# A change to a kernel

A Trainium2 kernel in raw Bass. Each change is traced through the code before it is run; then its result is given, and at the end why.

## The inputs

The reference program's inputs, by name, type and shape:

~~~text
x: float32 [512, 512]
src: int32 [16384]
dst: int32 [16384]
edge_type_4: int32 [16384]
edge_weight: float32 [16384]
L0_gnn_W: float32 [512, 512]
L0_gnn_b: float32 [512]
L0_gnn_diffusion_weights: float32 [4]
L1_gnn_W_self: float32 [512, 512]
L1_gnn_b_self: float32 [512]
L1_gnn_W_rel: float32 [4, 512, 512]
L1_gnn_b_rel: float32 [4, 512]
L1_gnn_ln1_g: float32 [512]
L1_gnn_ln1_b: float32 [512]
L1_gnn_ln2_g: float32 [512]
L1_gnn_ln2_b: float32 [512]
L1_gnn_W_ffn1: float32 [512, 1024]
L1_gnn_b_ffn1: float32 [1024]
L1_gnn_W_ffn2: float32 [1024, 512]
L1_gnn_b_ffn2: float32 [512]
L2_gnn_weight: float32 [512, 512]
L2_gnn_bias: float32 [512]
L3_gnn_Wl1: float32 [512, 512]
L3_gnn_bl1: float32 [512]
L3_gnn_Wr1: float32 [512, 512]
L3_gnn_Wl2: float32 [512, 512]
L3_gnn_bl2: float32 [512]
L3_gnn_Wr2: float32 [512, 512]
~~~

## The kernel

This version passes the check below. Parts that the changes do not touch are left out, as marked.

~~~python
from contextlib import ExitStack
import concourse.bass as bass
from concourse import mybir
F32 = mybir.dt.float32
F32R = mybir.dt.float32r
BF16 = mybir.dt.bfloat16
F16 = mybir.dt.float16
I32 = mybir.dt.int32
ALU = mybir.AluOpType
ACT = mybir.ActivationFunctionType
AX = mybir.AxisListType
PE, DVE = mybir.EngineType.PE, mybir.EngineType.DVE
P = 128
N = 512
D = 512
E = 16384
R = 4
NT = N // P
KT = D // P
# ... lines 20 to 25 left out
COLS = DB + TAIL
# ... lines 27 to 34 left out
OUT_R = R + 1
# ... lines 36 to 38 left out
HOPS = 3
HALF = N // 2
PRODUCTS = 7
STEPS = 8
SUMS = 4
GROUPS = 4
RELS = R + 1
AHEAD = 3
ADDS = 8
assert N == D and E % P == 0 and CH == P and NT * R * WIDE <= P and NT * OUT_R * COLS <= 512
def gnn_program(nc, x_in, src_in, dst_in, typ_in, wgt_in, w0_in, b0_in, dw_in, wself_in, bself_in, wrel_in, brel_in,
                g1_in, be1_in, g2_in, be2_in, wf1_in, bf1_in, wf2_in, bf2_in, w2_in, b2_in,
                wl1_in, bl1_in, wr1_in, wl2_in, bl2_in, wr2_in, out):
    with ExitStack() as keep:
        def sem(name):
            return keep.enter_context(nc.semaphore(name))
# ... lines 55 to 60 left out
        banks = keep.enter_context(nc.psum_tensor("bank", [P, 8, 512], F32))
# ... lines 62 to 71 left out
        h_t = sb("h_t", [P, KT, N], F32)
        with ExitStack() as between:
            spare = between.enter_context(nc.sbuf_tensor("spare", [P, 3 * NT * N], F32))
# ... lines 75 to 78 left out
        with ExitStack() as between:
            own_out = between.enter_context(nc.sbuf_tensor("own_out", [P, NT, D], F32))
# ... lines 81 to 84 left out
        b0 = sb("b0", [P, D], F32)
        dw = sb("dw", [P, HOPS + 1], F32)
        dw_sum = sb("dw_sum", [P, 1], F32)
        b0_loaded, dw_loaded, acc_ready = sem("b0_loaded"), sem("dw_loaded"), sem("acc_ready")
        steps_summed = sem("steps_summed")
        built, early_kept, late_kept = sem("built"), sem("early_kept"), sem("late_kept")
        proj_out, hi_ready, lo_ready, sym_ready = sem("proj_out"), sem("hi_ready"), sem("lo_ready"), sem("sym_ready")
        block = keep.enter_context(nc.Block())
        tails, block_out = build_matrices(nc, sem, sb, block, wall, x, ident, ones, eye, eps, slow_flag, load_flag, banks, psum, slots, h, h_t,
                       both_ways, bias, inv_cnt, hi[0], lo[0], cnt_b, b0, dw, dw_sum, b0_loaded, dw_loaded, acc_ready, steps_summed, built, early_kept, late_kept,
                       proj_out, hi_ready, lo_ready, sym_ready, x_in, src_in, dst_in, typ_in, wgt_in, w0_in, b0_in)
        run_blocks(nc, sem, block, wall, tails, late_kept, block_out, x, ident, ones, eye, eps, load_flag, psum, slots, h, h_t, spare, adj, cnt_r, own_out, both_ways, bias,
# ... lines 97 to 100 left out
def build_matrices(nc, sem, sb, block, wall, x, ident, ones, eye, eps, slow_flag, load_flag, banks, psum, slots, h, h_t,
# ... lines 102 to 118 left out
    if True:
# ... lines 120 to 125 left out
        iota_i, zeros = in_both(I32, N), in_both(BF16, N)
# ... lines 127 to 133 left out
        in_slots = carver(8 * KT * D, slots[:].rearrange("p a n -> p (a n)"))
# ... lines 135 to 138 left out
        in_slow = carver(8 * KT * D, slots[:].rearrange("p a n -> p (a n)"))
        slow_src, slow_key, slow_iota = in_slow(BF16, N), in_slow(BF16, 1 + V, N), in_slow(F16, R, N)
        slow_src_t, slow_key_t, slow_parts = in_slow(F32, CH), in_slow(F32, CH), in_slow(F32, V, CH)
        dst_loaded, src_loaded, typ_loaded, wgt_loaded = (sem(f"{n}_loaded") for n in ("dst", "src", "typ", "wgt"))
# ... lines 143 to 150 stand in the diff
        var_ready, std_ready, shift_ready, h_ready = sem("var0_ready"), sem("std0_ready"), sem("shift0_ready"), sem("h0_ready")
        t_ready, t_out, proj_ready = sem("h0_t_ready"), sem("h0_t_out"), sem("proj_ready")
# ... lines 153 to 170 left out
        def _(sp):
# ... lines 172 to 175 left out
            sp.dma_start(w0[:, 0:KT // 2, :], halves[0]).then_inc(w0_loaded[0], 16)
            sp.dma_start(x[:, 1, :], x_in[P:2 * P, :]).then_inc(x_loaded[1], 16)
            sp.dma_start(w0[:, KT // 2:KT, :], halves[1]).then_inc(w0_loaded[1], 16)
            for t in range(2, NT):
                sp.dma_start(x[:, t, :], x_in[t * P:(t + 1) * P, :]).then_inc(x_loaded[t], 16)
# ... lines 181 to 189 stand in the diff
                      allow_small_or_imprecise_dtypes=True).then_inc(const_ready, 1)
            pool.memset(eps[:], EPS).then_inc(const_ready, 1)
# ... lines 192 to 198 stand in the diff
                               pattern=[[-1, 2 * N - P]], channel_multiplier=1).then_inc(eye_set, 1)
        @block.scalar
        def _(act):
            act.dma_start(e_int[:, 1, :], src_in.rearrange(chunked, e=P)).then_inc(src_loaded, 16)
            act.dma_start(e_int[:, 2, :], typ_in.rearrange(chunked, e=P)).then_inc(typ_loaded, 16)
            act.wait_ge(const_ready, 2)
            act.activation(eps_root, eps[:], ACT.Sqrt)
            def empty(t):
                act.wait_ge(t_ready, t + 1)
                act.activation(h_t[:, :, t * P:(t + 1) * P], t_bank[t % 2].rearrange("p (k n) -> p k n", k=KT),
                               ACT.Copy).then_inc(t_out, 1)
            def keep_projection(m):
                act.wait_ge(proj_ready, m + 1)
                act.activation(hi0[:, m, :], proj_bank[m], ACT.Copy).then_inc(hi_ready, 1)
                act.activation(h[:, m, :], proj_bank[m], ACT.Copy).then_inc(proj_out, 1)
# ... lines 214 to 216 left out
            def normalise(t):
                act.wait_ge(shift_ready, t + 1)
                act.activation(h[:, t, :], x[:, t, :], ACT.Relu, bias=shift[:, t:t + 1], scale=rstd[:, t:t + 1])\
                    .then_inc(h_ready, 1)
            root(0)
            act.wait_ge(keys_t_ready, 1)
            act.activation(keys_t, keys_bank[:, 0:3 * P].rearrange("p (a c) -> p a c", a=3), ACT.Copy).then_inc(keys_out, 1)
# ... lines 224 to 239 left out
            def keep_block(b):
                act.wait_ge(chunk_done, closes(b) + 1)
                act.activation(wall[:, :, :, b * DB:(b + 1) * DB].rearrange("p r t d -> p t r d"),
                               block_of(b)[:, :, :, 0:DB], ACT.Copy).then_inc(block_out, 1)
                if b == NB - 1:
                    return
                act.activation(tails[:, :, :, b, :].rearrange("p r t d -> p t r d"),
                               block_of(b)[:, :, :, DB:COLS], ACT.Copy).then_inc(block_out, 1)
# ... lines 248 to 255 left out
        def _(dve):
            links = [0]
            def link(*steps):
                for ins in steps:
                    links[0] += 1
                    ins.then_inc(chain_sem, 1)
                dve.wait_ge(chain_sem, links[0])
# ... lines 263 to 272 left out
            base, bank_of, col_of = e_int[:, 0, 0:1], base_i[:, 1:2], base_i[:, 2:3]
# ... lines 274 to 286 left out
            dve.wait_ge(const_ready, 1)
# ... lines 288 to 308 left out
            dve.wait_ge(const_ready, 4)
# ... lines 310 to 369 left out
            def split_projection(m):
                dve.wait_ge(proj_out, m + 1)
                dve.tensor_tensor(lo0[:, m, :], h[:, m, :], hi0[:, m, :].bitcast(F32), ALU.subtract).then_inc(lo_ready, 1)
            at_branch = links[0]
            with dve.If_eq(slow, 0):
                types = chunks(keys_t[:, 2, :], 0, slice(0, CH // 2)).unsqueeze(2).broadcast_to([P, CH // 2, R, 2])
                kinds = pair_iota[:, 0:R, :].unsqueeze(1).broadcast_to([P, CH // 2, R, 2])
                dve.tensor_tensor(typ_hot, types, kinds, ALU.is_equal).then_inc(typ_set, 1)
                count_hot(0, WHOLE)
                moments(2)
                dve.wait_ge(typ_set, 1)
                for v in range(V):
                    by = chunks(parts[:, v, :], 0, slice(0, CH // 2)).unsqueeze(2).broadcast_to([P, CH // 2, R, 2])
                    dve.tensor_tensor(typ_wgt[:, v], typ_hot, by, ALU.mult).then_inc(typ_set, 1)
# ... lines 384 to 389 left out
                dve.wait_ge(typ_set, 1 + V)
# ... lines 391 to 397 left out
                link(add_tails(FULL_TAILS, NB // 4 * 3 - FULL_TAILS, slice(R, OUT_R)))
                keep_early_counts()
                split_projection(0)
                link(add_tails(NB // 4 * 3, 5, slice(R, OUT_R)))
                dve.tensor_copy(cnt_b[:, :, last][:, :, 0:P - 2 * DB], wall[:, R, :, N - P:N - 2 * DB]).then_inc(late_kept, 1)
                keep_last_counts()
            with dve.If_ne(slow, 0):
# ... lines 405 to 407 left out
                moments(3)
# ... lines 409 to 415 stand in the diff
                dve.wait_ge(parts_ready, 1)
                link(dve.tensor_copy(slow_parts, parts))
                dve.wait_ge(slow_t_ready, 2)
                link(dve.tensor_copy(slow_src_t, keys_bank[:, 0:P]))
                link(dve.tensor_copy(slow_key_t, keys_bank[:, P:2 * P]))
# ... lines 421 to 441 left out
                link(dve.memset(tails, 0.0))
# ... lines 443 to 445 left out
            dve.wait_ge(eye_set, 2)
        @block.tensor
        def _(pe):
# ... lines 449 to 455 stand in the diff
            for i in range(3):
# ... lines 457 to 462 left out
            pe.wait_ge(const_ready, 3)
# ... lines 464 to 466 left out
            def fill_h(t):
                pe.wait_ge(h_ready, t + 1)
                if t >= 2:
                    pe.wait_ge(t_out, t - 1)
                for k in range(KT):
                    ins = pe.transpose(t_bank[t % 2][:, k * P:(k + 1) * P], h[:, t, k * P:(k + 1) * P], ident[:])
                ins.then_inc(t_ready, 1)
# ... lines 474 to 481 left out
            for m in range(NT):
                pe.wait_ge(t_out, m + 1)
                for k in range(KT):
                    if m == 0 and k % (KT // 2) == 0:
                        pe.wait_ge(w0_loaded[k // (KT // 2)], 16)
# ... lines 487 to 502 left out
            def chunk(c, at):
                s, a, j = c // G % RING, c % G // 2, c % 2
                place = flat[:, bass.ds(at, NT * OUT_R * COLS)].rearrange("p (h r d) -> p h r d", h=NT, r=OUT_R)
# ... lines 506 to 556 left out
            def tile(t):
                return slice(t * P, (t + 1) * P)
# ... lines 559 to 562 left out
            pe.wait_ge(eye_set, 2)
# ... lines 564 to 578 left out
H_REL, H_FFN, H_SAGE1, H_SAGE2 = range(4)
FFN_TILES = [2, 0, 3, 1]
FILLS = [(what, t) for what in (H_REL, H_FFN, H_SAGE1, H_SAGE2) for t in (FFN_TILES if what == H_FFN else range(NT))]
B = 32
QB = P // B
def use_of(what, t):
    return FILLS.index((what, t))
def ffn_place(t):
    return FFN_TILES.index(t)
def run_blocks(nc, sem, block, wall, tails, late_kept, block_out, x, ident, ones, eye, eps, load_flag, psum, slots, h, h_t, spare, adj, cnt_r, own_out, both_ways, bias,
               inv_cnt, hi, lo, b0, dw, dw_sum, b0_loaded, dw_loaded, acc_ready, steps_summed, built, proj_out, hi_ready, lo_ready, sym_ready, dw_in, wself_in, bself_in, wrel_in, brel_in,
               g1_in, be1_in, g2_in, be2_in, wf1_in, bf1_in, wf2_in, bf2_in, w2_in, b2_in,
               wl1_in, bl1_in, wr1_in, wl2_in, bl2_in, wr2_in, out):
    with ExitStack() as ctx:
        def sb(name, shape, dt):
            return ctx.enter_context(nc.sbuf_tensor(name, shape, dt))
        def place(n, k=KT):
            return slots[:, n:n + k // KT, :].rearrange("p a (k n) -> p (a k) n", k=KT)
        wself, wrel = place(1), [place(2 + r) for r in range(R)]
        side = [slice(0, HALF), slice(HALF, N)]
        pair = [slice(0, 2), slice(2, NT)]
        in_spare = spare[:].rearrange("p (a k n) -> p a k n", k=2, n=HALF)
# ... lines 601 to 607 stand in the diff
        wf1 = spare[:, 0:KT * F1].rearrange("p (k n) -> p k n", k=KT)
        wf2 = place(4, GT)
        hid = place(6, GT)
        w2 = spare[:, KT * N:2 * KT * N].rearrange("p (k n) -> p k n", k=KT)
        P1, P2, P6, P7, P5, P4, P3 = range(PRODUCTS)
        SAGE_ORDER = [[P1, P2, P6, P7, P5, P4, P3], [P1, P6, P2, P7, P5, P4, P3]]
# ... lines 614 to 619 left out
        narrow = [row[:, side[i]].rearrange("p (k n) -> p k n", k=2) for row in (b0[:], both_ways[:, 0, :], both_ways[:, 1, :]) for i in range(2)]
# ... lines 621 to 648 left out
        dw_inv = sb("dw_inv", [P, HOPS, NT], F32)
# ... lines 650 to 655 left out
        rel_weight, rel_bias, rel_out = [wself] + wrel, [bself] + brel, [own_out[:]] + msg
# ... lines 657 to 665 left out
        TO_REL, MID, OUT_FFN, TO_GCN, TO_SAGE = range(5)
        NORMS = 5
# ... lines 668 to 670 left out
        h_ready = [sem(f"h_ready{n}") for n in range(NORMS)]
        t_ready, t_out = sem("t_ready"), sem("t_out")
        counts_kept, cnt_add, cnt_ready, cnt_t_ready, adj_ready = sem("counts_kept"), sem("cnt_add"), sem("cnt_ready"), sem("cnt_t_ready"), sem("adj_ready")
        inv_row_ready, deg_ready, deg_root_ready, wgt_deg_ready, wgt_deg_out = (
# ... lines 675 to 680 stand in the diff
            sem("msg_ready"), sem("msg_out"), sem("agg_ready"), sem("agg_out"))
        up_ready, up_out, up_sum, up_s_ready = sem("up_ready"), sem("up_out"), sem("up_sum"), sem("up_s_ready")
        down_ready, down_out = sem("down_ready"), sem("down_out")
        gcn_hi, last_lo, gcn_lo, near_ready, even_near_out, odd_near_out, gcn_ready, gcn_out = (
            sem("gcn_hi"), sem("last_lo"), sem("gcn_lo"), sem("near_ready"), sem("even_near_out"), sem("odd_near_out"), sem("gcn_ready"), sem("gcn_out"))
# ... lines 686 to 689 left out
        turned = [sem(f"turned{q}") for q in range(4)]
        chain_sem = sem("run_chain")
        main, t_bank, cnt_bank, misc_bank = psum[0:4], psum[4:6], psum[6], psum[7]
        hop_bank = [None, psum[4:8], psum[0:4], psum[4:8]]
        deg_bank = psum[6]
        gcn_bank = [psum[6], psum[7], psum[0], psum[1]]
# ... lines 696 to 723 left out
        def _(sp):
# ... lines 725 to 753 left out
            sp.dma_start(w2, tiled(w2_in)).then_inc(w2_loaded, 16)
# ... lines 755 to 758 left out
            sp.dma_start(out[N - P:N, side[0]], x[:, NT - 1, side[0]]).then_inc(out_stored, 16)
            sp.wait_ge(out_stored, 16 * (NT + 1))
        @block.gpsimd
        def _(pool):
# ... lines 763 to 774 left out
            def combine_messages(r):
# ... lines 776 to 779 left out
                pool.wait_ge(agg_msg_ready, SUMS * r + 1)
                pool.tensor_tensor(t2, b22, t1, ALU.subtract).then_inc(agg_msg_ready, 1)
                pool.tensor_tensor(b12, b22, b12, ALU.subtract).then_inc(agg_msg_ready, 1)
                pool.wait_ge(agg_msg_ready, SUMS * r + 2)
# ... lines 784 to 796 left out
            pool.wait_ge(acc_ready, NT)
# ... lines 798 to 801 left out
                pool.dma_start(wgt_sum[:], wall[:, r], accum_op=ALU.add).then_inc(wgt_add, 16)
# ... lines 803 to 808 stand in the diff
            pool.wait_ge(hop_ready, HOPS * NT)
# ... lines 810 to 841 left out
            def combine_own(layer):
# ... lines 843 to 845 left out
                pool.wait_ge(turned[wl], KT)
                pool.wait_ge(turned[wr], KT)
# ... lines 848 to 858 left out
            def base(layer, p):
# ... lines 860 to 877 left out
            def split_scaled(t):
                pool.wait_ge(gcn_hi, t + 1)
                pool.wait_ge(h_ready[TO_GCN], t + 1)
# ... lines 881 to 886 left out
            for t in range(NT):
                pool.wait_ge(h_ready[TO_SAGE], t + 1)
# ... lines 889 to 896 left out
        def _(act):
# ... lines 898 to 900 left out
            def root_by_degree(t):
                act.wait_ge(var_ready[TO_GCN], t + 1)
                act.activation(std[:, t:t + 1], mean_var[:, t, 1:2], ACT.Sqrt, bias=eps_deg[:, t:t + 1], scale=out_deg[:, t:t + 1])\
                    .then_inc(std_ready[TO_GCN], 1)
            def norm_relu(n, t):
                act.wait_ge(shift_ready[n], t + 1)
                act.activation(h[:, t, :], x[:, t, :], ACT.Relu, bias=shift[:, t:t + 1], scale=rstd[:, t:t + 1])\
                    .then_inc(h_ready[n], 1)
            def empty(use, to, how=ACT.Copy):
# ... lines 910 to 912 left out
            def empty_h(what, t):
                empty(use_of(what, t), h_t[:, :, t * P:(t + 1) * P], ACT.Relu if what == H_SAGE2 else ACT.Copy)
            act.wait_ge(steps_summed, 1)
            act.wait_ge(b0_loaded, 16)
            act.activation(b0[:], b0[:], ACT.Copy, scale=dw_sum[:]).then_inc(bias_weighed, 1)
            act.wait_ge(inv_row_ready, 1)
            for i in range(1, HOPS):
                for m in range(NT):
# ... lines 921 to 926 stand in the diff
                empty_h(H_REL, t)
            act.wait_ge(own_added, 16)
            act.wait_ge(built, 2)
            for t in range(NT):
                act.activation(cnt_r[:, t, :], count[t], ACT.Copy).then_inc(counts_kept, 1)
            def empty_ffn(t):
                at = ffn_place(t)
                empty(use_of(H_FFN, t), h_t[:, :, at * P:(at + 1) * P])
            def keep_up(i):
                act.wait_ge(up_ready, i + 1)
                act.activation(hid[:, NT + i, side[0]], first_bank[i][:, side[0]], ACT.Copy).then_inc(up_out, 1)
            def bend_first(i):
                act.wait_ge(up_ready, NT + i + 1)
                act.activation(hid[:, i, side[0]], first_bank[i][:, side[0]], ACT.Gelu, bias=bf1[:, i:i + 1]).then_inc(up_out, 1)
            def bend_rest(i):
                act.wait_ge(up_sum, up_sums(i, 4))
                act.activation(hid[:, i, side[1]], hid[:, i, side[1]], ACT.Gelu, bias=bf1[:, i:i + 1]).then_inc(up_out, 1)
# ... lines 944 to 964 left out
            def adjacency(t):
                act.wait_ge(cnt_t_ready, t + 1)
                act.activation(adj[:, t, :], (misc_bank if t % 2 else cnt_bank)[:], ACT.Copy).then_inc(adj_ready, 1)
# ... lines 968 to 978 left out
            def keep_near(k):
                act.wait_ge(near_ready, k + 1)
                act.activation(h_t[:, k, :], main[k][:], ACT.Copy).then_inc(even_near_out, 1)
            keep_near(0)
            keep_near(2)
            def keep_first(layer, p):
                act.wait_ge(sage_ready[layer], made(p, P1))
                act.activation(sage_rows[p][0], sage_bank[p][0][:], ACT.Copy).then_inc(first_kept, 1)
            def keep_upper(layer, p):
                act.wait_ge(sage_ready[layer], made(p, P2))
                act.activation(hi[layer][:, 2 * p, :], sage_bank[p][0][:], ACT.Copy).then_inc(out_hi, 1)
            def keep_lower(layer, p):
                act.wait_ge(lower_out, 2 * layer + p + 1)
                act.activation(hi[layer][:, 2 * p + 1, :], sage_rows[p][3], ACT.Copy).then_inc(out_hi, 1)
            root(TO_SAGE, 0)
            norm_relu(TO_SAGE, 0)
# ... lines 995 to 1002 stand in the diff
            norm_relu(TO_SAGE, 3)
            for layer in range(2):
                what = (H_SAGE1, H_SAGE2)[layer]
                if layer == 1:
                    empty_h(what, 0)
                    empty_h(what, 1)
                    keep_first(1, 0)
                empty_h(what, 2)
                keep_upper(layer, 0)
                empty_h(what, 3)
# ... lines 1013 to 1017 left out
            act.dma_start(out[N - P:N, side[1]], x[:, NT - 1, side[1]]).then_inc(out_stored, 16)
        @block.vector
        def _(dve):
            links = [0]
            def link(ins):
                links[0] += 1
                ins.then_inc(chain_sem, 1)
                dve.wait_ge(chain_sem, links[0])
# ... lines 1026 to 1045 left out
            def weigh_projection(m):
                dve.scalar_tensor_tensor(h[:, m, :], h[:, m, :], dw[:, 0:1], b0[:], ALU.mult, ALU.add).then_inc(acc_ready, 1)
# ... lines 1048 to 1051 left out
            link(dve.tensor_scalar(inv_row[:], row_sum[:], 1.0, None, ALU.max))
            dve.reciprocal(inv_row[:], inv_row[:]).then_inc(inv_row_ready, 1)
            dve.wait_ge(inv_row_ready, 1)
            for i in range(HOPS):
                link(dve.tensor_scalar(dw_inv[:, i, :], inv_row[:], dw[:, i + 1:i + 2], None, ALU.mult))
            dve.wait_ge(bias_weighed, 1)
# ... lines 1058 to 1064 stand in the diff
                for m in range(NT):
                    dve.wait_ge(hi_ready, i * NT + m + 1)
                    dve.scalar_tensor_tensor(lo[i % 2][:, m, :], hop_bank[i][m][:], inv_row[:, m:m + 1],
                                             hi[i % 2][:, m, :].bitcast(F32), ALU.mult, ALU.subtract).then_inc(lo_ready, 1)
                    if m > 0:
                        add_hop(i, m - 1)
                if i == 1:
                    add_hop(i, NT - 1)
            def rel_parts(q):
                return [bank[:].rearrange("p (k n) -> p k n", k=2) for bank in rel_bank[q]]
            def rel_sides(q):
                return [rel_bias[q][:, side[j]].unsqueeze(1).broadcast_to([P, 2, HALF]) for j in range(2)]
            def keep_right(q):
                dve.wait_ge(rel_rows_loaded, 16 * RELS)
                dve.wait_ge(msg_ready, rel_made(q, P1))
                dve.tensor_tensor(quarter(rel_out[q], 0, 1), rel_parts(q)[0], rel_sides(q)[1], ALU.add).then_inc(msg_out, 1)
# ... lines 1081 to 1096 stand in the diff
            dve.tensor_tensor(s1, a21, a22, ALU.add).then_inc(node_s_ready, 1)
            dve.wait_ge(node_s_ready, 1)
# ... lines 1099 to 1102 left out
            def weight_block(r, j, i):
                return wall[:, r, pair[i], side[j]]
            def sum_weights(r, n):
                a11, a12, a21, a22 = (weight_block(r, j, i) for j in range(2) for i in range(2))
                s1, s2, s4 = agg_s[r]
                if n == 0:
                    dve.wait_ge(wgt_add, 16 * (r + 1))
                else:
                    dve.wait_ge(agg_s_ready, SUMS * r + n)
                if n == 0:
                    ins = dve.tensor_tensor(s1, a21, a22, ALU.add)
                elif n == 1:
                    ins = dve.tensor_tensor(s2, s1, a11, ALU.subtract)
                elif n == 2:
                    ins = dve.tensor_tensor(a21, a11, a21, ALU.subtract)
# ... lines 1118 to 1136 stand in the diff
                dve.wait_ge(msg_ready, rel_made(q, P6))
                dve.wait_ge(msg_out, rel_step(q, 1))
                dve.tensor_tensor(c12, p6, c12, ALU.add).then_inc(msg_out, 1)
                sum_within(q, 1)
                dve.wait_ge(msg_ready, rel_made(q, P7))
                dve.wait_ge(msg_out, rel_step(q, 2))
                dve.tensor_tensor(c22, p74, c12, ALU.add).then_inc(msg_out, 1)
                sum_within(q, 2)
# ... lines 1145 to 1147 left out
                if q == RELS - 1:
                    dve.wait_ge(cnt_ready, 1)
# ... lines 1150 to 1155 stand in the diff
                dve.tensor_tensor(c21, c21, step, ALU.add).then_inc(msg_out, 1)
                dve.wait_ge(msg_ready, rel_made(q, P3))
                dve.tensor_tensor(c12, p53, c12, ALU.add).then_inc(msg_out, 1)
            dve.wait_ge(msg_ready, PRODUCTS * RELS)
            for n in range(SUMS):
                sum_weights(R - 1, n)
            dve.wait_ge(wgt_deg_ready, 1)
            link(dve.tensor_scalar(in_degs[:], deg_bank[:, 0:2 * NT], 1.0, None, ALU.max))
            dve.reciprocal(inv_degs[:], in_degs[:]).then_inc(wgt_deg_out, 1)
            def norm_ffn(t):
                moments(MID, t, h[:, t, :])
                affine_norm(MID, t, h[:, t, :], g1, be1, h[:, t, :]).then_inc(h_ready[MID], 1)
            def out_degrees():
                for t in range(NT):
                    ins = dve.scalar_tensor_tensor(linked[:, t, :], count[t], 0.0, eye_of(t), ALU.is_gt, ALU.add, accum_out=out_deg[:, t:t + 1])
                link(ins)
# ... lines 1172 to 1208 left out
            def turn(q, k):
                dve.wait_ge(sage_loaded[q], 16 * QB)
                raw = sage_raw[q].rearrange("p a n -> p (a n)").rearrange("p (o c t) -> p t o c", t=KT, c=B)
                dve.transpose(sage(q, k).rearrange("p (o c) -> p o c", c=B), raw[:, k]).then_inc(turned[q], 1)
            def upper_sum(i):
# ... lines 1214 to 1216 left out
                dve.tensor_tensor(first, up_bank[i % 2][0][:, side[0]], first, ALU.add).then_inc(up_sum, 1)
            def lower_sums(i):
# ... lines 1219 to 1221 left out
                dve.tensor_tensor(last, up_bank[i % 2][1][:, side[0]], first, ALU.add).then_inc(up_sum, 1)
                dve.wait_ge(up_sum, up_sums(i, 2))
                dve.tensor_tensor(last, up_bank[i % 2][2][:, side[0]], last, ALU.add).then_inc(up_sum, 1)
            def last_sums(i):
                first = hid[:, NT + i, side[0]]
                dve.wait_ge(up_ready, up_made(i, 4))
                dve.tensor_tensor(hid[:, i, side[1]], up_bank[i % 2][2][:, side[0]], first, ALU.add).then_inc(up_sum, 1)
                dve.wait_ge(up_ready, up_made(i, 5))
                dve.tensor_tensor(first, up_bank[i % 2][1][:, side[0]], first, ALU.add).then_inc(up_sum, 1)
# ... lines 1231 to 1264 left out
            for m in range(NT):
# ... lines 1266 to 1271 left out
                else:
                    for i, bank in enumerate((main[m], psum[4])):
                        dve.wait_ge(down_ready, m + i + 1)
                        dve.tensor_tensor(h[:, m, side[i]], bank[:, side[i]], h[:, m, side[i]], ALU.add).then_inc(down_out, 1)
# ... lines 1276 to 1285 left out
                link(dve.tensor_scalar(h[:, m, :], x[:, m, :], rstd[:, m:m + 1], shift[:, m:m + 1], ALU.mult, ALU.add))
# ... lines 1287 to 1289 left out
            for k in (1, 3):
                dve.wait_ge(near_ready, k + 1)
                dve.tensor_copy(h_t[:, k, :], main[k][:]).then_inc(odd_near_out, 1)
            for k in range(2, KT):
                turn(3, k)
            dve.wait_ge(inv_root_ready, 1)
            def sum_nodes(layer, p):
                a11, a12, a21, a22 = (h_t[:, pair[i], (2 * p + j) * P:(2 * p + j + 1) * P] for j in range(2) for i in range(2))
                s1, s2, s4 = sage_s[p]
                made_so_far = SUMS * (2 * layer + p)
                dve.wait_ge(t_out, use_of((H_SAGE1, H_SAGE2)[layer], 2 * p + 1) + 1)
                dve.tensor_tensor(s1, a21, a22, ALU.add).then_inc(sage_s_ready, 1)
                dve.wait_ge(sage_s_ready, made_so_far + 1)
                dve.tensor_tensor(s2, s1, a11, ALU.subtract).then_inc(sage_s_ready, 1)
                dve.tensor_tensor(a21, a11, a21, ALU.subtract).then_inc(sage_s_ready, 1)
# ... lines 1305 to 1318 stand in the diff
                dve.tensor_tensor(lo[layer][:, 2 * p, :], sage_bank[p][0][:], hi[layer][:, 2 * p, :].bitcast(F32), ALU.subtract)\
# ... lines 1320 to 1324 left out
            for layer in range(2):
                own = (h, x)[layer]
                if layer == 1:
                    sum_nodes(layer, 0)
                for p in range(2):
# ... lines 1330 to 1339 left out
                    dve.wait_ge(sage_ready[layer], made(p, P7))
# ... lines 1341 to 1365 left out
        def _(pe):
            slow = load_flag(pe, PE)
            def fill(use, blocks):
# ... lines 1369 to 1373 left out
            def fill_h(what, t, ready):
                pe.wait_ge(ready, (ffn_place(t) if what == H_FFN else t) + 1)
                spread = h[:, t, :].rearrange("p (c t) -> p t c", t=KT)
                fill(use_of(what, t), [spread[:, k] if what in (H_SAGE1, H_SAGE2) else h[:, t, k * P:(k + 1) * P] for k in range(KT)])
            def transposed(what, t):
                pe.wait_ge(t_out, use_of(what, t) + 1)
# ... lines 1380 to 1383 left out
            def tile(t):
                return slice(t * P, (t + 1) * P)
# ... lines 1386 to 1396 left out
            for i in range(1, HOPS + 1):
# ... lines 1398 to 1403 left out
                if i == HOPS:
                    pe.wait_ge(acc_ready, (i - 1) * NT)
# ... lines 1406 to 1409 left out
                for m, s in order:
# ... lines 1411 to 1414 left out
                    else:
                        pe.wait_ge(lo_ready, 1 if i == 1 else (i - 2) * NT + s + 2)
# ... lines 1417 to 1419 left out
                for m in range(2, NT):
                    for s in range(NT):
                        if (i, m, s) == (HOPS, NT - 1, 2):
                            fill_h(H_REL, 0, h_ready[TO_REL])
                        hop(m, s)
            a11, a12, a21, a22 = (quarter(h_t, j, i) for i in range(2) for j in range(2))
            s1, s2, s4 = node_s
            def half_product(bank, left, right, m, fresh):
                for k in range(2):
                    ins = pe.matmul(bank[:, m * HALF:(m + 1) * HALF], left[:, k, tile(m)], right[:, k, :],
# ... lines 1430 to 1437 left out
                    ins.then_inc(msg_ready, 1)
# ... lines 1439 to 1445 stand in the diff
            first_half(0, 0)
            first_half(1, 0)
            fill_h(H_REL, 1, h_ready[TO_REL])
# ... lines 1449 to 1453 left out
            fill_h(H_REL, 2, h_ready[TO_REL])
# ... lines 1455 to 1457 left out
            fill_h(H_REL, 3, h_ready[TO_REL])
            second(2)
            for q, n in REL_SEQ[2 * AHEAD:]:
# ... lines 1461 to 1463 left out
                if (q, n) == (RELS - 1, P1):
# ... lines 1465 to 1506 left out
            def agg_product(p, n, r):
                place = [(0, 0), (0, 1), (1, 0), (2, 1), (2, 0), (3, 0), (3, 1)][n]
# ... lines 1509 to 1519 left out
            for r in range(R):
                for n in range(PRODUCTS):
# ... lines 1522 to 1525 left out
                    if of_sums[n]:
                        pe.wait_ge(agg_s_ready, SUMS * r + of_sums[n])
                    if of_parts[n]:
                        pe.wait_ge(agg_msg_ready, SUMS * r + of_parts[n])
# ... lines 1530 to 1621 left out
            for q in range(NT):
                pe.wait_ge(adj_ready, NT + q + 1)
                if q < NT - 1:
                    pe.wait_ge(gcn_lo, q + 1)
                    for k in range(KT):
# ... lines 1627 to 1629 left out
                else:
                    pe.wait_ge(gcn_hi, NT)
                    for k in range(KT):
                        near(k, q, (hi,))
                    pe.wait_ge(last_lo, 1)
# ... lines 1635 to 1648 stand in the diff
                s1, s2, s4 = sage_s[p]
                t1, t2, t4 = sage_t[layer]
                left, right = {P1: (a11, b11), P2: (a12, b21), P6: (s2, t2), P7: (a21, b12), P5: (s1, t1), P4: (a22, t4), P3: (s4, b22)}[n]
                into = sage_bank[p][{P1: 0, P2: 0, P6: 1, P7: 2, P4: 2, P5: 3, P3: 3}[n]]
                for k in range(2):
# ... lines 1654 to 1659 stand in the diff
                for n in SAGE_ORDER[p]:
                    if (layer, p) == (0, 0) and n in (P6, P7, P5):
                        pe.wait_ge(gcn_out, 2 + (P6, P7, P5).index(n))
                    if n == P2:
                        pe.wait_ge(first_kept, so_far + 1)
                    elif n == P6:
                        pe.wait_ge(sage_s_ready, summed + 2)
                        pe.wait_ge(wide_t_ready, 2 * (SUMS * layer + 2))
                    elif n == P7:
                        pe.wait_ge(sage_s_ready, summed + 3)
                        pe.wait_ge(wide_t_ready, 2 * (SUMS * layer + 3))
                        if p == 1 and layer == 0:
                            pe.wait_ge(sage_sum, 1)
                    elif n == P4:
                        pe.wait_ge(sage_sum, 2 * so_far + 2)
                        pe.wait_ge(wide_t_ready, 2 * (SUMS * layer + 4))
                    elif n == P3:
                        pe.wait_ge(sage_s_ready, summed + 4)
# ... lines 1678 to 1686 stand in the diff
                        pe.wait_ge(out_lo, NT * layer + q + 1)
                    for part in (hi[layer], lo[layer]):
# ... lines 1689 to 1692 left out
            def means(layer, exact):
                for m in range(NT):
                    if m == 0:
                        pe.wait_ge(own_sum, 4 * layer + 2)
                    if (layer, m) == (1, NT - 1):
                        mean(layer, m, exact, main[m], side[0])
                        mean(layer, m, exact, psum[4], side[1])
                    else:
                        mean(layer, m, exact, main[m], slice(0, N))
                    if layer == 0 and m >= 2:
# ... lines 1703 to 1718 stand in the diff
                pe.wait_ge(sage_sum, 4 * layer + 4)
                pe.wait_ge(counts_kept, NT)
# ... lines 1721 to 1743 left out
~~~

## The check

Each version is built for the chip and then run in the instruction-level simulator with its race detector on. The run must end, and the outputs must be finite and agree with the reference within bounds. A version can fail by a data race, a semaphore race, a deadlock, NaN or inf, wrong values, a read of memory that it has not written, or a refusal by the build. The simulator fills memory that was never written with NaN and refuses most reads of bytes that still belong to an earlier tile. The race detector takes semaphore waits and drains, with what follows from them, as order. Queue order serves between TensorE's matmuls and transposes, except in the row-tile case below; on another engine it does not order a compute instruction's write after an earlier compute instruction's read, whatever the distance. It also counts as data races, when nothing orders them, two engines on one PSUM bank and 32-partition quadrant, reads included; two matmuls from different row tiles of one tiling mode into one bank and quadrant; and two Pool instructions in which different Q7 cores both read or both write the same 16 partitions, the cores being counted from each operand's start partition. A wait on an engine's compute instruction covers its earlier compute instructions. Most reads of SBUF or PSUM bytes last written under another tensor's name are refused, padding included.

## Change 1, to the kernel above

~~~diff
--- before.py
+++ after.py
@@ -143,8 +143,8 @@
         x_loaded = [sem(f"x{t}_loaded") for t in range(NT)]
         w0_loaded = [sem(f"w0{half}_loaded") for half in range(2)]
         const_set, ident_ready, const_ready = sem("const_set"), sem("ident_ready"), sem("const_ready")
-        zeros_set, typ_set = sem("zeros_set"), sem("typ_set")
-        eye_set, iota_ready = sem("eye_set"), sem("iota_ready")
+        typ_set = sem("typ_set")
+        eye_set = sem("eye_set")
         keys_ready, keys_t_ready, keys_out = sem("keys_ready"), sem("keys_t_ready"), sem("keys_out")
         plan_in, plan_t_ready, plan_ready = sem("plan_in"), sem("plan_t_ready"), sem("plan_ready")
         parts_ready, chain_sem = sem("parts_ready"), sem("build_chain")
@@ -181,9 +181,9 @@
             sp.dma_start(b0[:], b0_in.partition_broadcast(P)).then_inc(b0_loaded, 16)
         @block.gpsimd
         def _(pool):
-            pool.memset(zeros, 0.0).then_inc(zeros_set, 1)
+            pool.memset(zeros, 0.0).then_inc(const_set, 1)
             pool.memset(ident[:], 0.0).then_inc(const_set, 1)
-            pool.wait_ge(const_set, 1)
+            pool.wait_ge(const_set, 2)
             pool.affine_select(out=ident[:], in_=ident[:], compare_op=ALU.not_equal, fill=1.0, base=0,
                                pattern=[[-1, P]], channel_multiplier=1).then_inc(ident_ready, 1)
             pool.iota(due, pattern=[[0, 1]], base=0, channel_multiplier=PACE,
@@ -192,7 +192,7 @@
             pool.memset(ones[:], 1.0).then_inc(const_ready, 1)
             pool.iota(pair_iota, pattern=[[1, P], [0, 2]], base=0, channel_multiplier=0,
                       allow_small_or_imprecise_dtypes=True).then_inc(const_ready, 1)
-            pool.iota(iota_i, pattern=[[1, N]], base=0, channel_multiplier=0).then_inc(iota_ready, 1)
+            pool.iota(iota_i, pattern=[[1, N]], base=0, channel_multiplier=0).then_inc(const_ready, 1)
             pool.memset(eye[:], 0.0).then_inc(eye_set, 1)
             pool.wait_ge(eye_set, 1)
             pool.affine_select(out=eye[:], in_=eye[:], compare_op=ALU.not_equal, fill=1.0, base=N - P,
@@ -409,7 +409,7 @@
                 scale_and_shift(3)
                 dve.tensor_copy(e_f32[:, 0, :], src).then_inc(slow_in, 1)
                 dve.scalar_tensor_tensor(e_f32[:, 1, :], typ, float(N), dst, ALU.mult, ALU.add).then_inc(slow_in, 1)
-                dve.wait_ge(iota_ready, 1)
+                dve.wait_ge(const_ready, 5)
                 link(dve.tensor_copy(slow_iota[:, 0, :], iota_i))
                 for r in range(1, R):
                     link(dve.tensor_scalar(slow_iota[:, r, :], slow_iota[:, 0, :], float(r * N), None, ALU.add))
@@ -449,7 +449,7 @@
             def spin(n):
                 for _ in range(n):
                     pe.matmul(psum[7], zeros[:, 0:P], zeros, start=True, stop=True)
-            pe.wait_ge(zeros_set, 1)
+            pe.wait_ge(const_set, 1)
             spin(8)
             pe.wait_ge(ident_ready, 1)
             pe.wait_ge(keys_ready, 3)
@@ -601,7 +601,7 @@
         in_slot = slots[:, 0, :].rearrange("p (a k n) -> p a k n", k=2, n=HALF)
         rel_t = [[in_slot[:, i] for i in range(3)]] + [[in_spare[:, 3 * (r % 2) + i] for i in range(3)] for r in range(R)]
         node_s = [in_spare[:, 6 + i] for i in range(3)]
-        bias_step = b0[:, 0:HALF]
+        bias_step = [b0[:, 0:HALF], b0[:, HALF:N]]
         def quarter(of, rows, columns):
             return of[:, pair[rows], side[columns]]
         msg = [place(6), place(7), place(0), place(1)]
@@ -675,6 +675,7 @@
             sem("inv_row_ready"), sem("deg_ready"), sem("deg_root_ready"), sem("wgt_deg_ready"), sem("wgt_deg_out"))
         inv_root_ready = sem("inv_root_ready")
         hop_ready, bias_weighed = sem("hop_ready"), sem("bias_weighed")
+        last_scaled, last_added = sem("last_scaled"), sem("last_added")
         rel_t_ready, node_s_ready = sem("rel_t_ready"), sem("node_s_ready")
         agg_s_ready, agg_msg_ready = sem("agg_s_ready"), sem("agg_msg_ready")
         msg_ready, msg_out, agg_ready, agg_out = (
@@ -803,6 +804,9 @@
             pool.wait_ge(hop_ready, 2 * NT)
             pool.dma_start(wgt_sum[:], wall[:, 0]).then_inc(wgt_add, 16)
             pool.dma_start(cnt_sum[:], wall[:, R, 0:2, :]).then_inc(cnt_add, 16)
+            pool.wait_ge(last_scaled, 1)
+            pool.wait_ge(acc_ready, 2 * NT)
+            pool.tensor_tensor(h[:, NT - 1, :], h[:, NT - 1, :], b0[:], ALU.add).then_inc(last_added, 1)
             add_weights(1)
             pool.wait_ge(cnt_add, 16)
             pool.dma_start(cnt_sum[:], wall[:, R, 2:4, :], accum_op=ALU.add).then_inc(cnt_add, 16)
@@ -921,6 +925,9 @@
                     act.wait_ge(hop_ready, (i - 1) * NT + m + 1)
                     act.activation(hi[i % 2][:, m, :], hop_bank[i][m][:], ACT.Copy, scale=inv_row[:, m:m + 1])\
                         .then_inc(hi_ready, 1)
+            act.wait_ge(acc_ready, NT)
+            act.wait_ge(lo_ready, (HOPS - 1) * NT + 1)
+            act.activation(b0[:], hop_bank[HOPS - 1][NT - 1][:], ACT.Copy, scale=dw_inv[:, HOPS - 2, NT - 1:NT]).then_inc(last_scaled, 1)
             for t in range(NT):
                 root(TO_REL, t)
                 norm_relu(TO_REL, t)
@@ -995,8 +1002,8 @@
             root(TO_SAGE, 1)
             empty_h(H_SAGE1, 0)
             norm_relu(TO_SAGE, 1)
+            empty_h(H_SAGE1, 1)
             root(TO_SAGE, 2)
-            empty_h(H_SAGE1, 1)
             norm_relu(TO_SAGE, 2)
             keep_first(0, 0)
             root(TO_SAGE, 3)
@@ -1058,7 +1065,10 @@
             for m in range(NT):
                 weigh_projection(m)
             def add_hop(i, m):
-                dve.wait_ge(acc_ready, HOPS * NT + 1 if (i, m) == (HOPS, NT - 1) else (i - 1) * NT + m + 1)
+                if (i, m) == (HOPS, NT - 1):
+                    dve.wait_ge(last_added, 1)
+                else:
+                    dve.wait_ge(acc_ready, (i - 1) * NT + m + 1)
                 dve.scalar_tensor_tensor(h[:, m, :], hop_bank[i][m][:], dw_inv[:, i - 1, m:m + 1], h[:, m, :], ALU.mult, ALU.add)\
                     .then_inc(acc_ready, 1)
             for i in range(1, HOPS):
@@ -1081,16 +1091,18 @@
             for m in range(NT):
                 dve.wait_ge(hop_ready, (HOPS - 1) * NT + m + 1)
                 add_hop(HOPS, m)
-                dve.wait_ge(acc_ready, HOPS * NT + m + (0 if m == 0 else 1))
+                dve.wait_ge(acc_ready, HOPS * NT + m)
                 link(dve.scalar_tensor_tensor(x[:, m, :], h[:, m, :], 0.0, x[:, m, :], ALU.max, ALU.add))
                 moments(TO_REL, m, x[:, m, :])
                 scale_and_shift(TO_REL, m)
-                if m == 0:
-                    add_hop(HOPS - 1, NT - 1)
                 if m == 2:
                     keep_right(0)
                     keep_right(1)
             keep_right(2)
+            def make_step(q):
+                link(dve.tensor_tensor(bias_step[q % 2], rel_bias[q][:, side[0]], rel_bias[q][:, side[1]], ALU.subtract))
+            make_step(0)
+            make_step(1)
             a11, a12, a21, a22 = (quarter(h_t, j, i) for i in range(2) for j in range(2))
             s1, s2, s4 = node_s
             dve.wait_ge(t_out, use_of(H_REL, NT - 1) + 1)
@@ -1118,19 +1130,21 @@
                 else:
                     ins = dve.tensor_tensor(s4, a12, s2, ALU.subtract)
                 ins.then_inc(agg_s_ready, 1)
-            def sum_within(q, n):
-                if q >= 3:
-                    sum_weights(q - 2, n)
-                elif q == (0 if n == 0 else 1):
-                    sum_weights(0, n)
+            FIRST_SUMS = {(0, 4): 0, (1, 2): 1, (1, 3): 2, (2, 1): 3}
+            def sum_within(q, place):
+                if q >= AHEAD and place < SUMS:
+                    sum_weights(q - 2, place)
+                elif (q, place) in FIRST_SUMS:
+                    sum_weights(0, FIRST_SUMS[q, place])
             for q in range(RELS):
                 c11, c12, c21, c22 = (quarter(rel_out[q], i, j) for i in range(2) for j in range(2))
                 p16, p6, p74, p53 = rel_parts(q)
                 left, right = rel_sides(q)
-                step = bias_step.unsqueeze(1).broadcast_to([P, 2, HALF])
+                step = bias_step[q % 2].unsqueeze(1).broadcast_to([P, 2, HALF])
                 if q > 0:
                     dve.wait_ge(msg_out, rel_step(q - 1, STEPS))
-                link(dve.tensor_tensor(bias_step, rel_bias[q][:, side[0]], rel_bias[q][:, side[1]], ALU.subtract))
+                if q >= 2:
+                    make_step(q)
                 if q >= AHEAD:
                     keep_right(q)
                 sum_within(q, 0)
@@ -1150,6 +1164,7 @@
                 sum_within(q, 3)
                 dve.wait_ge(msg_ready, rel_made(q, P2))
                 dve.tensor_tensor(c11, p16, left, ALU.add).then_inc(msg_out, 1)
+                sum_within(q, 4)
                 dve.wait_ge(msg_ready, rel_made(q, P4))
                 dve.tensor_tensor(c21, p74, c12, ALU.add).then_inc(msg_out, 1)
                 dve.wait_ge(msg_out, rel_step(q, 6))
@@ -1305,14 +1320,14 @@
                 dve.wait_ge(sage_s_ready, made_so_far + 2)
                 dve.tensor_tensor(s4, a12, s2, ALU.subtract).then_inc(sage_s_ready, 1)
             for m in range(NT):
+                if m == NT - 1:
+                    sum_nodes(0, 0)
                 dve.wait_ge(gcn_ready, m + 1)
                 dve.wait_ge(gcn_biased, m + 1)
                 dve.scalar_tensor_tensor(x[:, m, :], gcn_bank[m][:], inv_root[:, m:m + 1], x[:, m, :], ALU.mult, ALU.add)\
                     .then_inc(gcn_out, 1)
                 dve.wait_ge(gcn_out, m + 1)
                 moments(TO_SAGE, m, x[:, m, :])
-                if m == NT - 1:
-                    sum_nodes(0, 0)
                 scale_and_shift(TO_SAGE, m)
             def split_upper(layer, p):
                 dve.wait_ge(out_hi, NT * layer + 2 * p + 1)
@@ -1439,7 +1454,7 @@
             def second(q):
                 pe.wait_ge(msg_out, rel_step(q, 1))
                 block_product(rel_bank[q][0], a12, quarter(rel_weight[q], 1, 0), False)
-            pe.wait_ge(acc_ready, HOPS * NT + 1)
+            pe.wait_ge(acc_ready, HOPS * NT - 1)
             for q in range(2):
                 pe.wait_ge(wrel_loaded[q], 16)
             transposed(H_REL, 0)
@@ -1635,14 +1650,6 @@
                     for k in range(KT):
                         near(k, q, (lo,))
             pe.wait_ge(w2_loaded, 16)
-            for m in range(NT):
-                for k in range(KT):
-                    if m == 0:
-                        pe.wait_ge(odd_near_out if k % 2 else even_near_out, k // 2 + 1)
-                    if (m, k) in ((2, 2), (3, 2)):
-                        fill_h(H_SAGE1, m - 2, h_ready[TO_SAGE])
-                    ins = pe.matmul(gcn_bank[m][:], h_t[:, k, tile(m)], w2[:, k, :], start=(k == 0), stop=(k == KT - 1))
-                ins.then_inc(gcn_ready, 1)
             def sage_product(layer, p, n):
                 a11, a12, a21, a22 = (h_t[:, pair[i], tile(2 * p + j)] for j in range(2) for i in range(2))
                 b11, b12, b21, b22 = (wall[:, q, pair[i], :] for i in range(2) for q in (2 * layer, 2 * layer + 1))
@@ -1654,6 +1661,21 @@
                     ins = pe.matmul(into[:], left[:, k, :], right[:, k, :], start=(n in (P1, P6, P7, P5) and k == 0), stop=False,
                                     skip_group_check=True)
                 ins.then_inc(sage_ready[layer], 1)
+            def open_sage():
+                pe.wait_ge(turned[0], KT)
+                pe.wait_ge(gcn_out, 1)
+                transposed(H_SAGE1, 0)
+                sage_product(0, 0, P1)
+            for m in range(NT):
+                for k in range(KT):
+                    if (m, k) == (NT - 1, KT - 1):
+                        open_sage()
+                    if m == 0:
+                        pe.wait_ge(odd_near_out if k % 2 else even_near_out, k // 2 + 1)
+                    if (m, k) in ((2, 2), (3, 2)):
+                        fill_h(H_SAGE1, m - 2, h_ready[TO_SAGE])
+                    ins = pe.matmul(gcn_bank[m][:], h_t[:, k, tile(m)], w2[:, k, :], start=(k == 0), stop=(k == KT - 1))
+                ins.then_inc(gcn_ready, 1)
             def sage_products(layer, p, between):
                 so_far = 2 * layer + p
                 summed = SUMS * so_far
@@ -1678,9 +1700,10 @@
                         pe.wait_ge(own_sum, 2 * so_far + 1)
                     elif n == P5 and p == 1:
                         pe.wait_ge(out_lo, NT * layer + 1)
-                    sage_product(layer, p, n)
-                    if n in between:
-                        fill_h(*between[n])
+                    if (layer, p, n) != (0, 0, P1):
+                        sage_product(layer, p, n)
+                    for fill in between.get(n, ()):
+                        fill_h(*fill)
             def mean(layer, m, exact, into, columns):
                 for q in range(NT):
                     if m == 0:
@@ -1703,16 +1726,14 @@
                         fill_h(H_SAGE2, m - 2, sage_out[0])
             for layer in range(2):
                 what, ready = ((H_SAGE1, h_ready[TO_SAGE]), (H_SAGE2, sage_out[0]))[layer]
-                pe.wait_ge(turned[2 * layer], KT)
                 if layer == 0:
-                    pe.wait_ge(gcn_out, 1)
-                    transposed(what, 0)
-                    sage_products(0, 0, {P1: (what, 2, ready), P7: (what, 3, ready)})
+                    sage_products(0, 0, {P1: [(what, 2, ready)], P7: [(what, 3, ready)]})
                 else:
+                    pe.wait_ge(turned[2], KT)
                     transposed(what, 0)
                     pe.wait_ge(own_sum, 4)
                     pe.wait_ge(sage_out[0], 2)
-                    sage_products(1, 0, {P1: (what, 2, ready), P7: (what, 3, ready)})
+                    sage_products(1, 0, {P1: [(what, 2, ready), (what, 3, ready)]})
                     pe.wait_ge(sage_out[0], NT)
                 transposed(what, 2)
                 sage_products(layer, 1, {})
~~~

### Trace

1. Hunks in order.
 - `zeros_set` and `iota_ready` are dropped. `zeros` counts on `const_set`, `iota_i` on `const_ready` (DVE waits for 5), and PE's spin waits `const_set` 1.
 - `bias_step` becomes two halves of `b0`.
 - `last_scaled` and `last_added` are new.
 - Pool adds `b0` into `h[:, NT-1]`. ACT writes `b0` from `hop_bank[2][3]`.
 - ACT moves `empty_h(H_SAGE1, 1)` before `root(TO_SAGE, 2)`.
 - DVE `add_hop(3,3)` waits `last_added`; `add_hop(2,3)` is removed; `make_step` is split out; the `sum_weights(0, n)` places move.
 - DVE's `sum_nodes(0, 0)` moves before the `gcn_ready` 4 wait.
 - PE's `acc_ready` wait goes from 13 to 11.
 - PE's gcn loop gains `open_sage`; `between` holds lists; layer 1 fills tile 3 after P1.

2. Constants. `const_set` goes 1 (`zeros`), 2 (`ident`), both on Pool. PE waits 1, the first instruction; `affine_select` waits 2, so the `ident` memset is finished. The passing code's ACT wait for `eps` at 2 and PE's 3 fit due = 1, eps = 2, ones = 3, `pair_iota` = 4. `iota_i` is then 5, which is what the slow path waits for. Earlier thresholds do not shift.

3. Is the ACT read of `hop_bank[2][3]` (psum[3]) ordered? ACT's last `hi` copy waited `hop_ready` (2-1)*4+3+1 = 8, so hop 2's bank 3 is complete. Then comes `act.wait_ge(lo_ready, (HOPS - 1) * NT + 1)` = 9. What does 9 mean? PE's hop waits are `1 if i == 1 else (i - 2) * NT + s + 2`: hop 2 needs s+2, so one increment precedes the hop-1 lows. Lows of i=1 are 2..5 and of i=2 are 6..9. So 9 is the DVE's read of psum[3] at m=3. DVE's later `add_hop(2, 2)` reads psum[2], and hop 3 writes psum[4:8]. No second engine sits on psum[3].

4. Is `b0` free for that write? Its last readers are `weigh_projection`, whose four increments take `acc_ready` to 4, and ACT waits `acc_ready` NT. The `dw_inv` links precede the weighing on DVE, so the scale is written too. The index `HOPS - 2` = 1 matches `add_hop(2, m)`'s `i - 1`. Operands are legal: ACT reads PSUM and writes SBUF; Pool's add is all SBUF F32.

5. `acc_ready` by hand: weighing 1..4; i=1 gives 5..8; i=2 gives 9, 10, 11 for m = 0..2; with m=3 removed, i=3 gives 12, 13, 14, 15. `add_hop(3, m)` waits 9+m for m = 0..2: 9, 10, 11, each the matching i=2 add. The later wait `HOPS * NT + m` is 12..15, each its own add. No threshold is out of reach.

6. Does Pool's add order with DVE on `h[:, 3]`? Pool waits `acc_ready` 8, which is `add_hop(1, 3)`, the last DVE writer before it, and `last_scaled`. DVE's next access is `add_hop(3, 3)` behind `last_added`. ACT's `norm_relu(TO_REL, 3)` comes later still. The sum still has every hop term. No cycle: ACT needs only DVE lows, and PE's printed hop waits name no later Pool count.

7. PE now waits 11 where it waited 13. The old 13 covered the DVE read of psum[3] (`add_hop(2,3)`); 11 does not cover ACT's new read. Could a relation product overwrite psum[3] early? PE has already run `fill_h(H_REL, 0, h_ready[TO_REL])` at (3, 3, 2), which waits `h_ready` 1. That increment is ACT's `norm_relu(TO_REL, 0)`, after the `last_scaled` activation on ACT, and a wait on an engine's compute instruction covers its earlier compute instructions. The same wait follows `add_hop(3, 0)`, so psum[4] is covered as well. The lowered count is redundant there.

8. `bias_step`. `make_step(0)` and `(1)` write both halves of `b0` after `add_hop(3, 3)` waited `last_added`, so Pool's read is over. `rel_bias` was waited for in `keep_right`. For q=2, half 0 was last read in q=0, behind `rel_step(1, STEPS)`; q=4 repeats this after q=3. The DVE read-after-write, which the Trainium skill's Vector engine page says needs a wait, is given by `link`.

9. `narrow` also names both halves of `b0`, and its users stand in left-out lines. Half 1 is newly live through q=3, while half 0 was already live through q=4. The printed lines show no clash.

10. `FIRST_SUMS`: n = 0 at (0,4), 1 at (1,2), 2 at (1,3), 3 at (2,1). Places run 0, 1, 2, 3, 4 within q, so n is in order, and r=1 starts at q=3. `agg_s_ready` counts stay sequential. `place < SUMS` keeps place 4 out for q ≥ 3. Pool's new waits delay `wgt_add` but depend on nothing later.

11. `open_sage` at (3, 3). It keeps the three waits of the removed lines: `turned[0]`, `gcn_out` 1, `transposed(H_SAGE1, 0)`. The gcn_out waits for P6, P7, P5 fit `sage_bank[0]` following the gcn banks 6, 7, 0, 1, and P1 takes the first. It starts a group in a bank other than psum[1], whose gcn group is still open, so by the PSUM page of the Trainium skill its cleared bits do not reach that partial sum. P1 reads `h_t` tile 0, pair 0; gcn m=3 reads tile 3.

12. Deadlock there? Fill 0 at (2,2) needs `h_ready` 1, from gcn m=0. Fill 1 at (3,2) needs `h_ready` 2, from m=1. ACT: empty 0, norm 1, empty 1 (fill 1 is released by norm 1), root 2 (m=2 finished on PE). DVE at m=3 runs `sum_nodes(0,0)` on t_out of tile 1, which does not need gcn m=3 finished. PE then finishes (3,3). All progress.

13. Does the earlier `sum_nodes` overwrite something gcn m=3 reads? In place it writes a21, tile 1 of `h_t`; gcn m=1 read that before fill 1, which t_out follows. s1, s2, s4 lie in `sage_s`, whose place is left out; an overlap with `w2` cannot be shown or excluded.

14. `sage_products`: P1 is skipped only for (0, 0), so `sage_ready[0]` still counts it once. `for fill in between.get(n, ())` binds a local of `sage_products`; `fill_h` uses the outer `fill`. `{}` gives no fills.

15. Layer 1, fill 3 after P1: it waits `sage_out[0]` 4, then P2 follows. ACT's empty 2 comes before `keep_upper`, and empty 3 after it, so ACT needs P2, which PE issues without needing empty 3. `sage_out[0]` tile 3 needs layer 0's means, already issued on PE. Bank t_bank[1] was last used by tile 1, which ACT empties before `keep_first(1, 0)`.

16. Weighing. No fault follows from printed lines. The riskiest new access is ACT's read of psum[3] against PE's relation products, closed by `fill_h(H_REL, 0, h_ready[TO_REL])`. What remains is aliasing of `narrow` and `sage_s`; if it struck, it would be a data race. The forecast is a pass.

Verdict before the run: it passes the check (chance of passing: 79 in 100).

### Result

The version passed the check. It also gave the right result on a Trainium2 chip.

## Why change 1 passed

A near version failed with a data race:

~~~text
PsumBankConflict: PSUM bank conflict (core 0): DVE READ(bank) and the earlier Activation READ(bank) both use PSUM bank 3, partitions 0-31, and nothing orders them: the earlier instruction is Activation instruction #97 and engine DVE is only synchronized with Activation instructions through #96.
Prior Instruction I-2233 : ACT Activation wait:S[acc_ready]>=4 out=[dt.float32@b0_set:[[512, 128], [1, 512]]] in=[dt.float32@bank_set+1536:[[4096, 128], [1, 512]], 0, dt.float32@dw_inv_set+7:[[12, 128], [1, 1]], 0] func=ActivationFunctionType.Copy  update:S[last_scaled]++1
[cut]
~~~

From that version to this one:

~~~diff
--- before.py
+++ after.py
@@ -927,4 +927,5 @@
                         .then_inc(hi_ready, 1)
             act.wait_ge(acc_ready, NT)
+            act.wait_ge(lo_ready, (HOPS - 1) * NT + 1)
             act.activation(b0[:], hop_bank[HOPS - 1][NT - 1][:], ACT.Copy, scale=dw_inv[:, HOPS - 2, NT - 1:NT]).then_inc(last_scaled, 1)
             for t in range(NT):
~~~

It could most easily have broken at PSUM bank 3, `hop_bank[HOPS - 1][NT - 1]`. ACT first copies it to `hi`. That lets DVE read it for `lo`, since DVE waits only for `hi_ready`. ACT's new activation into `b0` then reads the same bank. `act.wait_ge(acc_ready, NT)` is met by the four `weigh_projection` adds, long before that DVE read, so it orders nothing here.

The line that holds is `act.wait_ge(lo_ready, (HOPS - 1) * NT + 1)`, that is 9. PE's threshold `(i - 2) * NT + s + 2` gives 9 at i = 3, s = 3, so 9 is the low part of hop 2, m = 3: the DVE read itself.

The near version differs in that line alone. Its message names the ACT instruction waiting `S[acc_ready]>=4` and updating `last_scaled` as #97, with DVE synchronized only through #96, likely the last `hi` copy. The DVE instruction is not named; likely it is the `lo` subtraction at m = 3.

The deciding rule is in the message and in the check: two engines on one bank and quadrant conflict, reads included. The Trainium skill's PSUM page measures read against read as `PSUM_COLLISION` with wrong data. The near version on a chip: not run.

The trace in hindsight. The forecast was right. Step 3 decided it: "9 is the DVE's read of psum[3] at m=3" recounts as one earlier increment, 2..5 for hop 1 and 6..9 for hop 2. Step 16 ranks the new read against PE's relation products as riskiest, whereas the near run broke on DVE's read, already closed in step 3.

Step 3 takes the one earlier increment from PE's thresholds, because some `split_projection` calls are left out. Step 11 infers the places in `sage_bank`. Steps 9 and 13 rest on left-out users of `narrow` and the left-out place of `sage_s`; the passing run settles both doubts for the checker, and the correct chip result agrees.

To carry over. When a change adds a read of a PSUM bank on one engine, find the last read of that bank by every other engine and check that a wait or drain, with what follows from them, orders the two reads; a wait that only protects the destination buffer does not order two reads.
